# A change to a kernel

A Trainium2 kernel in raw Bass. Each change is traced through the code before it is run; then its result is given, and at the end why.

## The inputs

From the reference program:

~~~python
kernel_name = 'mk_seq_preln_d1_jaxref_r8_cba4a3'
~~~

The reference program's inputs, by name, type and shape:

~~~text
L0_attn_x: float32 [8, 512, 128]
L0_attn_Wq: float32 [128, 128]
L0_attn_Wk: float32 [128, 128]
L0_attn_Wv: float32 [128, 128]
L0_attn_Wo: float32 [128, 128]
L0_attn_gn_weight: float32 [128]
L0_attn_gn_bias: float32 [128]
L0_ffn_n1_w: float32 [128]
L0_ffn_n2_w: float32 [128]
L0_ffn_wq: float32 [128, 128]
L0_ffn_wk: float32 [128, 128]
L0_ffn_wv: float32 [128, 128]
L0_ffn_wo: float32 [128, 128]
L0_ffn_qn_w: float32 [8]
L0_ffn_kn_w: float32 [8]
L0_ffn_gate_w: float32 [4, 128]
L0_ffn_e0_up: float32 [256, 128]
L0_ffn_e0_down: float32 [128, 256]
L0_ffn_e1_w1: float32 [256, 128]
L0_ffn_e1_w2: float32 [256, 128]
L0_ffn_e1_down: float32 [128, 256]
L0_ffn_e2_l1: float32 [256, 128]
L0_ffn_e2_l2: float32 [256, 256]
L0_ffn_e2_l3: float32 [256, 256]
L0_ffn_e2_l4: float32 [128, 256]
L0_ffn_e3_down: float32 [128, 128]
L0_ffn_e3_up: float32 [256, 128]
L0_ffn_e3_out: float32 [128, 256]
~~~

## The kernel

This version passes the check below. Parts that the changes do not touch are left out, as marked.

~~~python
import numpy as np
from contextlib import ExitStack
import concourse.bass as bass
from concourse import mybir
B, T, C = 8, 512, 128
H, D = 16, 8
NT = T // 128
G, J = 4, 4
SW = 32
SHIFT = 3 * D
M0 = 32
CM = C - M0
E = 4
HID = 256
EPS_LN, EPS_RMS = 1e-5, 1.1920929e-07
NEG = -1e30
FMAX = float(np.finfo(np.float32).max)
RSQRT_SEED = 0x5F3759DF
PROJECTION = ("t_id", "w_qkv1")
ROTATION = ("t_cos", "t_sin", "t_state", "t_g128")
NH = J // 2
CH = C
GK = NT * NH
LAG = 2 * GK
FIRST, LAST = -2, B + 2
WEIGH_AT = {5: (-1, 2, 0), 9: (-1, 2, 1), 13: (-1, 3, 0), 17: (-1, 3, 1), 21: (0, 0, 0), 25: (0, 0, 1), 29: (0, 1, 0)}
MT_AT = {1: (-1, 3), 9: (0, 0), 17: (0, 1), 25: (0, 2)}
NF = 8
SIDE_UNITS = {
    0: [(1, "SC00"), (1, "SC01"), (0, "S200"), (0, "S201"), (-2, "G0"), (-2, "U0"), (1, "SC02"), (1, "SC03")],
    1: [(1, "SC10"), (1, "SC11"), (0, "S202"), (0, "S203"), (-2, "G1"), (-2, "U1"), (1, "SC12"), (1, "SC13")],
    2: [(-2, "L10"), (-2, "L11"), (-2, "D3")],
    3: [(1, "SC20"), (1, "SC21"), (-2, "L20"), (1, "SC22"), (1, "SC23"), (-2, "L21")],
# ... lines 34 to 66 left out
}
SPLIT2_AT = {29: (1, 0, 1), 30: (1, 1, 2), 31: (1, 2, 4), 32: (0, 0, 2), 33: (0, 2, 4)}
SPLIT1_AT = {20: (1, 0, 2), 21: (1, 2, 4), 22: (0, 0, 1), 24: (0, 1, 2), 26: (0, 2, 3), 28: (0, 3, 4)}
FILLED = []
for it in range(FIRST, LAST):
    for place in sorted(SIDE_UNITS):
        FILLED += [(name, it + off) for off, name in SIDE_UNITS[place] if 0 <= it + off < B]
UNIT = {u: i for i, u in enumerate(FILLED)}
def tables():
# ... lines 76 to 92 left out
    return {
# ... lines 94 to 101 left out
        "t_first": np.tile((np.arange(E)[None, :] < np.arange(E)[:, None]).astype(f).reshape(1, E * E), (128, 1)),
    }
def build(nc, A):
    f32, f32r, bf16, i32 = mybir.dt.float32, mybir.dt.float32r, mybir.dt.bfloat16, mybir.dt.int32
    ALU, ACT, AX = mybir.AluOpType, mybir.ActivationFunctionType, mybir.AxisListType
    ctx = ExitStack()
    with ctx:
        def sb(name, shape, dt=f32):
            return ctx.enter_context(nc.sbuf_tensor(name, shape, dt))
        def pb(name, shape):
            return ctx.enter_context(nc.psum_tensor(name, shape, f32))
        def sem(name):
            return ctx.enter_context(nc.semaphore(name))
# ... lines 115 to 140 left out
        stack_k = sb("stack_k", [128, NT, H, SW])
        qs1 = sb("qs1", [128, G, T], f32r)
        ks1 = sb("ks1", [128, G, T], f32r)
        qs = sb("qs", [128, 2, G, T], f32r)
        ks = sb("ks", [128, 2, G, T], f32r)
        state = sb("state", [128, 3, C])
        qT = sb("qT", [128, T])
        p = sb("p", [128, J * 128 * (4 + 3 + 2 + 1)])
        PE_AT = [0, 2048, 3584, 4608, 5120]
# ... lines 150 to 159 left out
        h0 = sb("h0", [128, 2, T])
# ... lines 161 to 168 left out
        def stacked(s, t):
            return stack_q[t // 2][:, t % 2] if s == 0 else stack_k[:, t]
# ... lines 171 to 190 left out
        def counted(name, gain=1):
            s = sem(name)
            gains[s] = gain
            return s
# ... lines 195 to 200 left out
        consts_cleared = sem("consts_cleared")
        side_filled = sem("side_filled")
        m_filled = counted("m_filled", G * GK)
        max_read = counted("max_read", G * GK)
        e_filled = counted("e_filled", G * GK)
        exp_done = counted("exp_done", G * GK)
        exp_masked = counted("exp_masked", G * GK)
# ... lines 208 to 221 left out
        low1_ready = counted("low1_ready", 4)
        copied1_a = counted("copied1_a", G)
        copied1_b = counted("copied1_b", G)
        state_read = counted("state_read")
        state_ready = counted("state_ready", 2)
# ... lines 227 to 242 left out
        q2_weighted = counted("q2_weighted")
        low2_k = counted("low2_k")
        low2_q = counted("low2_q", 2)
        copied2_a = counted("copied2_a", G)
        copied2_b = counted("copied2_b", G)
        v2_laid = counted("v2_laid")
        n2_read = counted("n2_read", 2)
# ... lines 250 to 267 left out
        def count(s, b, n):
            return b * gains[s] + n
        def on(b):
            return 0 <= b < B
        def bc(ap, n):
            return ap.unsqueeze(len(ap.shape)).broadcast_to(list(ap.shape) + [n])
        SIDE_READ = {"N20": (n2_read, 1), "N21": (n2_read, 2), "AO": (aoT_ready, 1), "WO2": (y_ready, 1), "XF": (xfT_ready, 1),
# ... lines 275 to 280 left out
        for g in range(G):
            for s in range(2):
                SIDE_READ[f"S1{s}{g}"] = ((copied1_a, copied1_b)[g % 2], 2 * (1 - s) + g // 2 + 1)
                SIDE_READ[f"S2{s}{g}"] = ((copied2_a, copied2_b)[g % 2], 2 * (1 - s) + g // 2 + 1)
        for t in range(NT):
            SIDE_READ[f"DN{t}"] = (down_read, t + 1)
# ... lines 287 to 291 left out
        def scores_at(it, k):
            g, i = (2 + k // GK) % G, k % GK
            return (it - 1 if k < LAG else it), g, i // NH, i % NH
        def pieces(ap, blocks=NT):
            return ap.rearrange("p (t c) -> p t c", t=blocks)
        block = ctx.enter_context(nc.Block())
        @block.tensor
        def _(pe):
            def side(name, b):
                n = UNIT[name, b]
                if n >= len(px):
                    prev, pb_ = FILLED[n - len(px)]
                    s, c = SIDE_READ[prev]
                    pe.wait_ge(s, count(s, pb_, c))
                return px[n % len(px)]
            def transposed(dst, src):
                for t in range(NT):
                    last = nc.tensor.transpose(dst[:, t * 128:(t + 1) * 128], src(t), ident[:])
                last.then_inc(side_filled, 1)
            def maxima(b, k):
                g, qt, hp = k // GK, k % GK // NH, k % NH
                if k == 0:
                    pe.wait_ge(copied2_a, count(copied2_a, b, G))
                    pe.wait_ge(copied2_b, count(copied2_b, b, G))
                if count(max_read, b, k) > 0:
                    pe.wait_ge(max_read, count(max_read, b, k))
                n = 128 * qt
                for i in range(2):
                    rows = slice(SW * (2 * hp + i), SW * (2 * hp + i) + SHIFT)
                    nc.tensor.matmul(mb[:, i, 0:n + 128], qs[rows, b % 2, g, n:n + 128], ks[rows, b % 2, g, 0:n + 128],
                                     start=True, stop=False, skip_group_check=True)
                for i in range(2):
                    last = nc.tensor.matmul(mb[:, i, n:n + 128], idb[:], negb[:], start=False, stop=True, skip_group_check=True)
                last.then_inc(m_filled, 1)
            def exponents(it, k):
# ... lines 327 to 335 left out
                for i in range(2):
                    rows = slice(SW * (2 * hp + i), SW * (2 * hp + i) + SHIFT + 1)
                    last = nc.tensor.matmul(eb[:, i, 0:n], ks[rows, b % 2, g, 128 * kt:128 * kt + 128],
                                            qs[rows, b % 2, g, 128 * kt:T], start=True, stop=True)
                last.then_inc(e_filled, 1)
            def weigh(b, g, half):
                if not on(b):
# ... lines 343 to 360 left out
            def maxima_transposed(b, g):
                dst = side(f"MT{g}", b)
                pe.wait_ge(max_read, count(max_read, b, GK * (g + 1)))
                nc.tensor.transpose(dst[0:J * NT, 0:128], mneg[:, g].rearrange("p j t -> p (j t)"), ident[:])\
                    .then_inc(side_filled, 1)
            def retained_scores(b, t, pair):
                if t == 0 and pair == (0, 1):
                    pe.wait_ge(copied1_a, count(copied1_a, b, G))
                    pe.wait_ge(copied1_b, count(copied1_b, b, G))
                at = slice(128 * t, 128 * t + 128)
                dst = [side(f"SC{t}{j}", b) for j in pair]
                for g in range(G):
                    for j in pair:
                        rows = slice(SW * j, SW * j + SHIFT)
                        last = nc.tensor.matmul(dst[j % 2][:, 128 * g:128 * g + 128], ks1[rows, g, at], qs1[rows, g, at],
                                                start=True, stop=True)
                        if g == G - 1:
                            last.then_inc(side_filled, 1)
            def retain(b, t):
                at = slice(128 * t, 128 * t + 128)
# ... lines 381 to 396 left out
            def output(dst, src, w, n):
                for t in range(NT):
                    last = nc.tensor.matmul(dst[:, t * n:(t + 1) * n], src[:, t * 128:(t + 1) * 128], w[:], start=True, stop=True)
                last.then_inc(side_filled, 1)
            def qkv(name, b, t, src, w):
                dst = side(name, b)
                nc.tensor.matmul(dst[:, 0:3 * C], src[:, 128 * t:128 * t + 128], w[:], start=True, stop=True)\
                    .then_inc(side_filled, 1)
            def split(b, layer, s, g0, g1):
                for g in range(g0, g1):
                    transposed(side(f"S{layer}{s}{g}", b), lambda t: stacked(s, t)[:, J * g:J * g + J, :].rearrange("p j s -> p (j s)"))
            def up(name, b, w, m, src, blocks=1):
                dst = side(name, b)
                n = w.shape[-1] // blocks
                for k in range(blocks):
                    last = nc.tensor.matmul(dst[:, :], w[:, k * n + m * 128:k * n + (m + 1) * 128], src(k),
                                            start=k == 0, stop=k == blocks - 1)
                last.then_inc(side_filled, 1)
            def experts(b, place, half=None):
                whole = lambda k: xfT[:, :]
# ... lines 417 to 439 left out
            def down(b, t):
                if t == 0:
                    pe.wait_ge(h_ready, count(h_ready, b, 13))
                    pe.wait_ge(h1_ready, count(h1_ready, b, 2))
                dst = side(f"DN{t}", b)
                for e, (h, w) in enumerate(((h0, "w_dn0"), (h1, "w_dn1"), (hA, "w_dn2"), (h3, "w_dn3"))):
                    for k in range(2):
                        last = nc.tensor.matmul(dst[:, e * CM:(e + 1) * CM], h[:, k, t * 128:(t + 1) * 128],
                                                ww[w][:, k * CM:(k + 1) * CM], start=k == 0, stop=k == 1)
                last.then_inc(side_filled, 1)
            def before(b, s):
                if s == 1:
                    dst = side("N1", b)
                    pe.wait_ge(outT_ready, count(outT_ready, b, 1))
                    output(dst, chT, centre, C)
                if s == 7:
                    dst = side("ON", b)
                    pe.wait_ge(nat_ready, count(nat_ready, b, 1))
                    transposed(dst, lambda t: nat[:, t, :])
                if s == 8:
                    dst = side("WO1", b)
                    pe.wait_ge(onT_ready, count(onT_ready, b, 1))
                    output(dst, chT, wo1, C)
                if s == 14:
                    dst = side("H", b)
                    pe.wait_ge(nat_ready, count(nat_ready, b, 2))
                    transposed(dst, lambda t: nat[:, t, :])
                if s in (15, 16, 17, 18):
                    pe.wait_ge(hT_ready, count(hT_ready, b, 1))
                    qkv(f"Q2{s - 15}", b, s - 15, chT, w2)
                if s in SPLIT2_AT:
                    n, g0, g1 = SPLIT2_AT[s]
                    pe.wait_ge(high2_ready, count(high2_ready, b, 2 - n))
                    if n:
                        pe.wait_ge(low2_k, count(low2_k, b, 1))
                    else:
                        pe.wait_ge(low2_q, count(low2_q, b, 2))
                    split(b, 2, n, g0, g1)
            def lead(b, s):
                if s == 3:
                    dst = side("XN", b)
                    pe.wait_ge(xn_ready, count(xn_ready, b, 1))
                    transposed(dst, lambda t: xn[:, t, :])
                if s in (9, 10, 11, 12):
                    pe.wait_ge(xnT_ready, count(xnT_ready, b, 1))
                    qkv(f"Q1{s - 9}", b, s - 9, xnT, w1)
                if s == 17:
                    dst = side("QT", b)
                    pe.wait_ge(qk1_ready, count(qk1_ready, b, 1))
                    transposed(dst, lambda t: qk[:, 0, t, :])
                if s == 19:
                    dst = side("ST", b)
                    for t in range(NT - 1):
                        values = v1x[:, t, SHIFT:SHIFT + H * SW].rearrange("p (h s) -> p h s", s=SW)[:, :, 0:D]
                        last = nc.tensor.matmul(dst[:, t * C:(t + 1) * C], qk[:, 1, t, :], values, start=True, stop=True)
                    last.then_inc(side_filled, 1)
                if s in SPLIT1_AT:
                    n, g0, g1 = SPLIT1_AT[s]
                    pe.wait_ge(high1_ready, count(high1_ready, b, 2 - n))
                    pe.wait_ge(low1_ready, count(low1_ready, b, 4 - 2 * n))
                    split(b, 1, n, g0, g1)
            def tail(b, s):
                if s in (13, 21):
                    x = (s - 13) // 8
                    dst = side(f"N2{x}", b)
                    pe.wait_ge(oT_ready, count(oT_ready, b, x + 1))
                    transposed(dst, lambda t: oT[:, x, t * 128:(t + 1) * 128])
                if s == 22:
                    dst = side("AO", b)
                    pe.wait_ge(n2_read, count(n2_read, b, 2))
                    transposed(dst, lambda t: nat2[:, t, :])
                if s == 23:
                    dst = side("WO2", b)
                    pe.wait_ge(aoT_ready, count(aoT_ready, b, 1))
                    output(dst, aoT, wo2, CM)
                if s == 30:
                    dst = side("XF", b)
                    pe.wait_ge(xf_ready, count(xf_ready, b, 1))
                    transposed(dst, lambda t: nat2[:, t, :])
                if s == 31:
                    dst = side("GATE", b)
                    pe.wait_ge(xfT_ready, count(xfT_ready, b, 1))
                    output(dst, xfT, ww["w_gate"], E)
            pe.wait_ge(projection_loaded, 16 * len(PROJECTION))
            pe.wait_ge(pool_cleared, 1)
            for it in range(FIRST, LAST):
# ... lines 526 to 528 left out
                for place in range(NF):
# ... lines 530 to 537 left out
                    else:
                        if on(it + 1):
                            retained_scores(it + 1, t, (0, 1))
                        if place in (0, 1) and on(it):
                            before(it, G * GK + place)
                        if on(it - 2):
                            experts(it - 2, place, 0)
# ... lines 545 to 548 left out
                for s in range(G * GK):
# ... lines 550 to 557 left out
                    if on(it + 1):
                        before(it + 1, s)
                    if s in MT_AT and on(it + MT_AT[s][0]):
                        maxima_transposed(it + MT_AT[s][0], MT_AT[s][1])
# ... lines 562 to 566 left out
        def _(act):
            A_ = nc.scalar.activation
            def side(name, b):
                act.wait_ge(side_filled, UNIT[name, b] + 1)
                return px[UNIT[name, b] % len(px)]
            def exponents(it, k):
                b, g, kt, hp = scores_at(it, k)
                if not on(b):
                    return
                i8 = GK * g + NH * kt + hp
                act.wait_ge(e_filled, count(e_filled, b, i8 + 1))
                if hp == 0:
                    visits = count(weighed, b, 2 * g - 2 + (1 if kt < 2 else 2))
                    if visits > 0:
                        act.wait_ge(weighed, visits)
                    if g == 2 and on(b + 2):
                        act.wait_ge(retained, count(retained, b + 2, NT))
                n = T - 128 * kt
                A_(p2[kt][:, 2 * hp:2 * hp + 2, :], eb[:, :, 0:n], ACT.Exp, scale=float(D) ** -0.5).then_inc(exp_done, 1)
            def unmasked(b, t, j):
                src = side(f"SC{t}{j}", b)
                if j == 1:
                    if on(b - 2):
                        act.wait_ge(weighed, count(weighed, b - 2, 3 + min(t, 1)))
                    if t >= 2:
                        act.wait_ge(retained, count(retained, b, t - 1))
                A_(p1[:, t % 2, j], src[:, :], ACT.Copy).then_inc(p1_copied, 1)
            def hidden(name, b, dst, func):
                src = side(name, b)
                A_(dst, src[:, :], func).then_inc(h_ready, 1)
            def experts(b, place, half=None):
                halves = (0, 1) if half is None else (half,)
                if place in (0, 1):
                    hidden(f"G{place}", b, sil[:, place, :], ACT.Silu)
                if place == 2:
                    if on(b + 2):
                        act.wait_ge(low2_k, count(low2_k, b + 2, 1))
                        act.wait_ge(low2_q, count(low2_q, b + 2, 2))
                        act.wait_ge(side_filled, UNIT["S203", b + 2] + 1)
                    hidden("L10", b, hA[:, 0, :], ACT.Gelu)
                    hidden("L11", b, hA[:, 1, :], ACT.Gelu)
                    hidden("D3", b, h3a, ACT.Gelu)
                if place == 3:
                    act.wait_ge(h1_ready, count(h1_ready, b, 2))
                    for m in halves:
                        hidden(f"L2{m}", b, hB[:, m, :], ACT.Gelu)
                if place == 4:
                    for m in range(2):
                        hidden(f"U3{m}", b, h3[:, m, :], ACT.Gelu)
                if place == 5:
                    for m in halves:
                        hidden(f"L3{m}", b, hA[:, m, :], ACT.Gelu)
                if place == 6:
                    for m in range(2):
                        hidden(f"U0{m}", b, h0[:, m, :], ACT.Gelu)
            def down(b, t):
                src = side(f"DN{t}", b)
                if t == 0:
                    act.wait_ge(wts_ready, count(wts_ready, b, 1))
                    if b:
                        act.wait_ge(out_ready, count(out_ready, b, 0))
                for e in range(E):
                    i = A_(weighted[:, t, e, :], src[:, e * CM:(e + 1) * CM], ACT.Copy, scale=wts[:, t, e:e + 1])
                i.then_inc(down_read, 1)
            def before(b, s):
                if s == 0:
                    act.wait_ge(retained, count(retained, b, NT))
                    A_(chT[:, :], po[:, :], ACT.Copy).then_inc(outT_ready, 1)
                if s == 1:
                    src = side("N1", b)
                    A_(o1[:].rearrange("p t c -> p (t c)"), src[:, :], ACT.Copy)
                    A_(hB[:, 0, :], src[:, :], ACT.Square).then_inc(o1_squared, 1)
                if s == 7:
                    src = side("ON", b)
                    A_(chT[:, :], src[:, :], ACT.Identity, scale=ww["w_gn"][:, 0:1], bias=ww["w_gn"][:, 1:2])\
                        .then_inc(onT_ready, 1)
                if s == 14:
                    src = side("H", b)
                    A_(chT[:, :], src[:, :], ACT.Copy, scale=ww["w_n12"][:, 0:1]).then_inc(hT_ready, 1)
                if s in (15, 16, 17, 18):
                    t = s - 15
                    src = side(f"Q2{t}", b)
                    if t == 0 and on(b + 1):
                        act.wait_ge(sin_ready, count(sin_ready, b + 1, 2))
                        act.wait_ge(cos_ready, count(cos_ready, b + 1, 1))
                    A_(raw[:, t, :], src[:, 0:2 * C], ACT.Copy)
                    A_(v2[:, t, :], src[:, 2 * C:3 * C], ACT.Copy).then_inc(raw2_ready, 1)
                if s == 27:
                    act.wait_ge(k2_normed, count(k2_normed, b, 1))
                    high(1).then_inc(high2_ready, 1)
                if s == 29:
                    act.wait_ge(q2_weighted, count(q2_weighted, b, 1))
                    high(0).then_inc(high2_ready, 1)
                if s in SPLIT2_AT:
                    n, g0, g1 = SPLIT2_AT[s]
                    if b >= 2:
                        act.wait_ge(e_filled, count(e_filled, b - 2, G * GK))
                    for g in range(g0, g1):
                        src = side(f"S2{n}{g}", b)
                        A_((qs, ks)[n][:, b % 2, g, :], src[:, :], ACT.Copy).then_inc((copied2_a, copied2_b)[g % 2], 1)
            def high(s):
                step = (1, 2)[s]
                for m in range(2):
                    src = qk[:, s, 2 * m:2 * m + 2, :].rearrange("p t (h d) -> p (t h) d", d=D)
                    dst = (stack_q[m] if s == 0 else stack_k[:, 2 * m:2 * m + 2]).rearrange("p t h s -> p (t h) s")
                    part = dst[:, :, 0:SHIFT].rearrange("p a (r d) -> p a r d", d=D)[:, :, 0:step + 1:step, :]
                    i = A_(part.bitcast(f32r), src.unsqueeze(2).broadcast_to([128, 2 * H, 2, D]), ACT.Copy)
                return i
            def lead(b, s):
                if s == 3:
                    src = side("XN", b)
                    A_(xnT[:, :], src[:, :], ACT.Copy).then_inc(xnT_ready, 1)
                if s in (9, 10, 11, 12):
                    t = s - 9
                    src = side(f"Q1{t}", b)
                    A_(raw[:, t, :], src[:, 0:2 * C], ACT.Copy)
                    values = v1x[:, t, SHIFT:SHIFT + H * SW].rearrange("p (h s) -> p h s", s=SW)[:, :, 0:D]
                    A_(values, src[:, 2 * C:3 * C].rearrange("p (h d) -> p h d", d=D), ACT.Copy).then_inc(raw1_ready, 1)
                if s == 17:
                    src = side("QT", b)
                    A_(qT[:, :], src[:, :], ACT.Copy).then_inc(qT_ready, 1)
                if s == 18:
                    high(1).then_inc(high1_ready, 1)
                if s == 19:
                    high(0).then_inc(high1_ready, 1)
                if s in SPLIT1_AT:
                    n, g0, g1 = SPLIT1_AT[s]
                    for g in range(g0, g1):
                        src = side(f"S1{n}{g}", b)
                        A_((qs1, ks1)[n][:, g, :], src[:, :], ACT.Copy).then_inc((copied1_a, copied1_b)[g % 2], 1)
            def tail(b, s):
                if s == 22:
                    src = side("AO", b)
                    A_(aoT[:, :], src[:, :], ACT.Copy).then_inc(aoT_ready, 1)
                if s in (25, 26):
                    act.wait_ge(y_ready, count(y_ready, b, 1))
                    if b:
                        act.wait_ge(out_ready, count(out_ready, b, 0))
                    for t in (0, 1) if s == 25 else (2, 3):
                        i = A_(weighted[:, t, 0:2, 0:C // 2], z[:, b % 3, t, :].rearrange("p (e c) -> p e c", e=2), ACT.Square, accum_out=gsum[:, t:t + 1])
                    i.then_inc(ysq_ready, 1)
                if s == 30:
                    src = side("XF", b)
                    A_(xfT[:, :], src[:, :], ACT.Copy, scale=ww["w_n12"][:, 1:2]).then_inc(xfT_ready, 1)
                if s == G * GK:
                    act.wait_ge(logits_ready, count(logits_ready, b, 1))
                    A_(gl[:, 3], gl[:, 2], ACT.Exp).then_inc(gexp_ready, 1)
            def maxima_transposed(b, g):
                src = side(f"MT{g}", b)
                if b:
                    act.wait_ge(shift_ready[g], count(shift_ready[g], b, 0))
                A_(mT[0:J * NT, g, :], src[0:J * NT, 0:128], ACT.Copy).then_inc(mT_ready, 1)
            act.wait_ge(rotation_loaded, 16 * len(ROTATION))
            act.wait_ge(pool_cleared, 1)
            for it in range(FIRST, LAST):
                if it == FIRST + 1:
                    act.wait_ge(consts_made, 1)
                    act.wait_ge(loaded, 16 * (len(ww) + 7 - len(PROJECTION + ROTATION)))
                for place in range(NF):
                    t = {0: 0, 1: 1, 3: 2, 5: 3}.get(place)
                    if place == 3 and on(it - 2):
                        tail(it - 2, G * GK)
                    if t is not None and on(it + 1):
                        unmasked(it + 1, t, 1)
                    if place in (0, 1) and on(it):
                        before(it, G * GK + place)
                    if on(it - 2):
                        experts(it - 2, place, 0 if place in (3, 5) else None)
                    if t is not None and on(it + 1):
                        unmasked(it + 1, t, 3)
                    if on(it - 2) and place in (3, 5):
                        experts(it - 2, place, 1)
                if on(it + 1):
                    before(it + 1, 0)
                for s in range(G * GK):
                    exponents(it, s)
                    if s in (1, 3, 5, 7) and on(it - 2):
                        down(it - 2, s // 2)
                    if s and on(it + 1):
                        before(it + 1, s)
                    if s in MT_AT and on(it + MT_AT[s][0]):
                        maxima_transposed(it + MT_AT[s][0], MT_AT[s][1])
                    if on(it + 2):
                        lead(it + 2, s)
                    if on(it - 1):
                        tail(it - 1, s)
        @block.vector
        def _(dve):
            V = nc.vector
            done = [0]
            def step(ins):
                ins.then_inc(dve_step, 1)
                done[0] += 1
                dve.wait_ge(dve_step, done[0])
            def side(name, b):
                dve.wait_ge(side_filled, UNIT[name, b] + 1)
                return px[UNIT[name, b] % len(px)]
            def halving(name):
                v, i, y, t = (a[:] for a in scratch[name])
                step(V.tensor_scalar(i, v.bitcast(i32), 1, None, ALU.logical_shift_right))
                step(V.tensor_scalar(y.bitcast(i32), i, -1, RSQRT_SEED, ALU.mult, ALU.add))
                newton(name)
            def newton(name):
                v, i, y, t = (a[:] for a in scratch[name])
                step(V.tensor_tensor(t, y, y, ALU.mult))
                step(V.scalar_tensor_tensor(t, t, -0.5, v, ALU.mult, ALU.mult))
                step(V.scalar_tensor_tensor(y, t, 1.5, y, ALU.add, ALU.mult))
            def moments(src, n):
                for t in range(NT):
                    i = V.bn_stats(stats[:, n, t, :], src[:, t, :])
                step(i)
                for t in range(NT):
                    i = V.bn_aggr(mv[:, n, t, :], stats[:, n, t, :])
                step(i)
            def maxima(b, k):
                g, qt, hp = k // GK, k % GK // NH, k % NH
                dve.wait_ge(m_filled, count(m_filled, b, k + 1))
                if k % GK == 0 and b:
                    dve.wait_ge(mT_ready, count(mT_ready, b - 1, g + 1))
                V.tensor_reduce(mneg[:, g, 2 * hp:2 * hp + 2, qt], mb[:, :, 0:128 * (qt + 1)], AX.X, ALU.max, negate=True)\
                    .then_inc(max_read, 1)
            def masked(b, t, j):
                src = side(f"SC{t}{j}", b)
                if j == 0:
                    if on(b - 2):
                        dve.wait_ge(weighed, count(weighed, b - 2, 3 + min(t, 1)))
                    if t >= 2:
                        dve.wait_ge(retained, count(retained, b, t - 1))
                V.tensor_tensor(p1[:, t % 2, j].rearrange("p (g n) -> p g n", g=G), src[:].rearrange("p (g n) -> p g n", g=G),
                                tri[:].unsqueeze(1).broadcast_to([128, G, 128]), ALU.mult).then_inc(p1_ready, 1)
            def take_output(b, x):
                dve.wait_ge(weighed, count(weighed, b, 4 * (x + 1)))
                V.tensor_copy(oT[:, x, :], po[:]).then_inc(oT_ready, 1)
            def experts(b, place):
                if place in (0, 1):
                    src = side(f"U{place}", b)
                    dve.wait_ge(h_ready, count(h_ready, b, 1 + place))
                    V.tensor_tensor(h1[:, place, :], src[:], sil[:, place, :], ALU.mult).then_inc(h1_ready, 1)
                if place == 6:
                    router(b)
            def logits(b):
                src = side("GATE", b)[:, 0:NT * E].rearrange("p (t e) -> p t e", e=E)
                V.tensor_scalar(gl[:, 0], src, 0.0, FMAX, ALU.max, ALU.min)
                V.tensor_scalar(gl[:, 1], src, 0.0, -FMAX, ALU.min, ALU.max).then_inc(logits_read, 1)
                dve.wait_ge(logits_read, count(logits_read, b, 1))
                step(V.tensor_tensor(gl[:, 4], gl[:, 0], gl[:, 1], ALU.add))
                step(V.tensor_reduce(bsum[:, 0, :], gl[:, 4], AX.X, ALU.max))
                V.tensor_tensor(gl[:, 2], gl[:, 4], bc(bsum[:, 0, :], E), ALU.subtract).then_inc(logits_ready, 1)
            def router(b):
# ... lines 816 to 821 left out
                V.tensor_tensor(beats[:, 0], pf, pe_, ALU.is_gt)
                step(V.tensor_tensor(beats[:, 1], pf, pe_, ALU.is_ge))
                step(V.tensor_tensor(beats[:, 2], beats[:, 1], beats[:, 0], ALU.subtract))
                first = ww["t_first"][:].unsqueeze(1).broadcast_to([128, NT, E * E])
                flat = lambda k: beats[:, k].rearrange("p t e f -> p t (e f)")
                step(V.tensor_tensor(flat(1), flat(2), first, ALU.mult))
                step(V.tensor_tensor(flat(2), flat(0), flat(1), ALU.add))
                step(V.tensor_reduce(gl[:, 6], beats[:, 2], AX.X, ALU.add))
                step(V.tensor_scalar(gl[:, 7], gl[:, 6], 1.5, None, ALU.is_lt))
                step(V.tensor_tensor(gl[:, 6], gl[:, 7], gl[:, 5], ALU.mult))
                step(V.tensor_reduce(bsum[:, 0, :], gl[:, 6], AX.X, ALU.add))
                step(V.tensor_scalar(bsum[:, 1, :], bsum[:, 0, :], 1e-8, None, ALU.add))
                step(V.reciprocal(bsum[:, 2, :], bsum[:, 1, :]))
                if b:
                    dve.wait_ge(down_read, count(down_read, b, 0))
                V.tensor_tensor(wts[:], gl[:, 6], bc(bsum[:, 2, :], E), ALU.mult).then_inc(wts_ready, 1)
            def before(b, s):
                rv, _, ry, _ = scratch["norm1"]
                if s == 2:
                    dve.wait_ge(o1_squared, count(o1_squared, b, 1))
                    step(V.tensor_reduce(red[:], hB[:, 0, :].rearrange("p (h d) -> p h d", d=D), AX.X, ALU.add))
                    step(V.tensor_scalar(rv[:], red[:], 1.0 / D, EPS_LN, ALU.mult, ALU.add))
                if s == 3:
                    halving("norm1")
                if s in (4, 5):
                    newton("norm1")
                if s == 6:
                    V.tensor_tensor(nat[:].rearrange("p t (h d) -> p (t h) d", d=D), o1[:].rearrange("p t (h d) -> p (t h) d", d=D),
                                    bc(ry[:], D), ALU.mult).then_inc(nat_ready, 1)
                if s == 9:
                    if b >= 3:
                        dve.wait_ge(base_ready, count(base_ready, b - 3, 1))
                    src = side("WO1", b)
                    V.tensor_tensor(x1[:, b % 3], x_in[:, b % 2], pieces(src[:]), ALU.add).then_inc(x1_ready, 1)
                    dve.wait_ge(x1_ready, count(x1_ready, b, 1))
                    if b:
                        dve.wait_ge(z_ready, count(z_ready, b, 0))
                    moments(x1[:, b % 3], 1)
                rv, ry = scratch["pre"]
                if s == 10:
                    step(V.tensor_scalar(rv[:, 0:NT], mv[:, 1, :, 1], EPS_LN, None, ALU.add))
                    V.scalar_tensor_tensor(rv[:, NT:2 * NT], rv[:, 0:NT], EPS_RMS, mv[:, 1, :, 1], ALU.mult, ALU.add)\
                        .then_inc(var_ready["pre"], 1)
                if s == 12:
                    dve.wait_ge(root_ready["pre"], count(root_ready["pre"], b, 1))
                    for t in range(NT):
                        i = V.tensor_scalar(nat[:, t, :], x1[:, b % 3, t, :], mv[:, 1, t, 0:1], ry[:, NT + t:NT + t + 1],
                                            ALU.subtract, ALU.mult)
                    i.then_inc(nat_ready, 1)
                rv, _, ry, _ = scratch["norm2"]
                if s in (19, 22):
                    m = (s - 19) // 3
                    dve.wait_ge(sq2_ready, count(sq2_ready, b, m + 1))
                    i = V.tensor_reduce(red2[:, 64 * m:64 * m + 64],
                                        sq[:, 2 * m:2 * m + 2, :].rearrange("p t (h d) -> p (t h) d", d=D),
                                        AX.X, ALU.add)
                    if m:
                        step(i)
                        step(V.tensor_scalar(rv[:], red2[:], 1.0 / D, EPS_RMS, ALU.mult, ALU.add))
                if s == 23:
                    halving("norm2")
                if s in (24, 25):
                    newton("norm2")
                if s in (26, 27):
                    if s == 26 and on(b + 1):
                        dve.wait_ge(low1_ready, count(low1_ready, b + 1, 4))
                    for n in (27 - s,):
                        V.tensor_tensor(qk[:, n].rearrange("p t (h d) -> p t h d", d=D),
                                        raw[:, :, n * C:n * C + C].rearrange("p t (h d) -> p t h d", d=D),
                                        bc(ry[:].rearrange("p (t s h) -> p t s h", t=NT, s=2)[:, :, n, :], D), ALU.mult)\
                            .then_inc((q2_normed, k2_normed)[n], 1)
                if s == 28:
                    dve.wait_ge(high2_ready, count(high2_ready, b, 1))
                    V.tensor_tensor(stack_k[:, :, :, D:2 * D].bitcast(f32r), qk[:, 1].rearrange("p t (h d) -> p t h d", d=D),
                                    stack_k[:, :, :, 0:D], ALU.subtract).then_inc(low2_k, 1)
            def lead(b, s):
                rv, ry = scratch["lead"]
                if s == 3 - NF:
                    dve.wait_ge(x_loaded, count(x_loaded, b, 16))
                    moments(x_in[:, b % 2], 0)
                if s == 4 - NF:
                    V.tensor_scalar(rv[:], mv[:, 0, :, 1], EPS_LN, None, ALU.add).then_inc(var_ready["lead"], 1)
                if s == 6 - NF:
                    dve.wait_ge(root_ready["lead"], count(root_ready["lead"], b, 1))
                    for t in range(NT):
                        i = V.tensor_scalar(xn[:, t, :], x_in[:, b % 2, t, :], mv[:, 0, t, 0:1], ry[:, t:t + 1],
                                            ALU.subtract, ALU.mult)
                    i.then_inc(xn_ready, 1)
                if s in (11, 13):
                    m = (s - 11) // 2
                    dve.wait_ge(raw1_ready, count(raw1_ready, b, 2 * m + 2))
                    tt = slice(2 * m, 2 * m + 2)
                    halves = lambda ap, k: ap.rearrange("p t (h d) -> p t h d", d=D)[:, :, :, 4 * k:4 * k + 4]
                    for k in range(2):
                        i = V.tensor_tensor(halves(sq[:, tt, :], k), halves(raw[:, tt, :], 1 - k), halves(sin_t[:, tt, :], k), ALU.mult)
                    i.then_inc(sin_ready, 1)
                if s == 20:
                    src = side("ST", b)
                    V.tensor_tensor(state[:], pieces(src[:, 0:3 * C], 3), ww["t_state"][:].unsqueeze(1).broadcast_to([128, 3, C]),
                                    ALU.mult).then_inc(state_read, 1)
                    dve.wait_ge(state_read, count(state_read, b, 1))
                    for t in (1, 2):
                        V.scalar_tensor_tensor(state[:, t, :], state[:, t - 1, :], ww["t_g128"][:, 0:1], state[:, t, :],
                                               ALU.mult, ALU.add).then_inc(state_ready, 1)
                        dve.wait_ge(state_ready, count(state_ready, b, t))
            def tail(b, s):
                if s == 18:
                    take_output(b, 1)
                if s in (14, 21):
                    x = (s - 14) // 7
                    src = side(f"N2{x}", b)[:].rearrange("p (a e) -> p a e", e=2 * D)
                    step(V.reciprocal(rcp[:, x, :], src[:, :, D]))
                    V.tensor_tensor(nat2[:, :, 64 * x:64 * x + 64].rearrange("p t (s d) -> p t s d", d=D),
                                    src[:, :, 0:D].rearrange("p (t s) d -> p t s d", t=NT),
                                    bc(rcp[:, x, :].rearrange("p (t s) -> p t s", t=NT), D), ALU.mult).then_inc(n2_read, 1)
                if s == 24:
                    src = side("WO2", b)
                    dve.wait_ge(z_ready, count(z_ready, b, NT))
                    V.tensor_tensor(z[:, b % 3, :, M0:C], z[:, b % 3, :, M0:C], pieces(src[:, 0:NT * CM]), ALU.add)\
                        .then_inc(y_ready, 1)
                rv, ry = scratch["tail"]
                if s == 27:
                    dve.wait_ge(ysq_ready, count(ysq_ready, b, 2))
                    V.tensor_scalar(rv[:], gsum[:], 1.0 / C, EPS_RMS, ALU.mult, ALU.add).then_inc(var_ready["tail"], 1)
                if s == 29:
                    dve.wait_ge(root_ready["tail"], count(root_ready["tail"], b, 1))
                    for t in range(NT):
                        i = V.tensor_scalar(nat2[:, t, :], z[:, b % 3, t, :], ry[:, t:t + 1], None, ALU.mult)
                    i.then_inc(xf_ready, 1)
                if s == G * GK:
                    logits(b)
            dve.wait_ge(rotation_loaded, 16 * len(ROTATION))
            for it in range(FIRST, LAST):
                if it == FIRST + 1:
                    dve.wait_ge(loaded, 16 * (len(ww) + 7 - len(PROJECTION + ROTATION)))
                    dve.wait_ge(masks_loaded, 16)
                    V.tensor_copy(idb[:], ident[:])
                    V.tensor_copy(negb[:], p[:, 0:128])
                    V.tensor_tensor(wqk[:], ww["w_qk"][:, 0:D], ww["w_qk"][:, D:2 * D], ALU.mult).then_inc(consts_made, 1)
                    dve.wait_ge(consts_made, 1)
                for place in range(NF):
                    t = {0: 0, 1: 1, 3: 2, 5: 3}.get(place)
                    if place == 0 and on(it - 2):
                        tail(it - 2, G * GK)
                    if t is not None and on(it + 1):
                        masked(it + 1, t, 0)
                    if place == 1 and on(it - 1):
                        take_output(it - 1, 0)
                    if on(it - 2):
                        experts(it - 2, place)
                    if t is not None and on(it + 1):
                        masked(it + 1, t, 2)
                    if on(it + 2):
                        lead(it + 2, place - NF)
                for s in range(G * GK):
                    if on(it):
                        maxima(it, s)
                    if on(it + 1):
                        before(it + 1, s)
                    if on(it + 2):
                        lead(it + 2, s)
                    if on(it - 1):
                        tail(it - 1, s)
        @block.gpsimd
        def _(pool):
            Q = nc.gpsimd
            def exponents(it, k):
                b, g, kt, hp = scores_at(it, k)
                if not on(b):
                    return
                i8 = GK * g + NH * kt + hp
                pool.wait_ge(exp_done, count(exp_done, b, i8 + 1))
                diag = p2[kt][:, 2 * hp:2 * hp + 2, 0:128]
                Q.affine_select(out=diag, in_=diag, compare_op=ALU.is_ge, fill=0.0, base=0, pattern=[[0, 2], [1, 128]],
                                channel_multiplier=-1).then_inc(exp_masked, 1)
            def masked(b, t):
                for n in range(2):
                    pool.wait_ge(p1_copied, count(p1_copied, b, 2 * t + n + 1))
                    part = p1[:, t % 2, 2 * n + 1].rearrange("p (g n) -> p g n", g=G)
                    Q.affine_select(out=part, in_=part, compare_op=ALU.is_ge, fill=0.0, base=0, pattern=[[0, G], [1, 128]],
                                    channel_multiplier=-1).then_inc(p1_masked, 1)
            def down(b, t):
                pool.wait_ge(down_read, count(down_read, b, t + 1))
                Q.tensor_tensor(weighted[:, t, 0:2, :], weighted[:, t, 0:2, :], weighted[:, t, 2:4, :], ALU.add)\
                    .then_inc(sum_step, 1)
                pool.wait_ge(sum_step, count(sum_step, b, 2 * t + 1))
                Q.tensor_tensor(weighted[:, t, 0, :], weighted[:, t, 0, :], weighted[:, t, 1, :], ALU.add)\
                    .then_inc(sum_step, 1)
                pool.wait_ge(sum_step, count(sum_step, b, 2 * t + 2))
                Q.tensor_tensor(yout[:, t, M0:C], yout[:, t, M0:C], weighted[:, t, 0, :], ALU.add).then_inc(out_ready, 1)
            def root(b, name):
                rv, ry = scratch[name]
                pool.wait_ge(var_ready[name], count(var_ready[name], b, 1))
                Q.tensor_tensor(ry[:], rv[:], mhalf[:].broadcast_to([128, rv.shape[1]]), ALU.pow).then_inc(root_ready[name], 1)
            def before(b, s):
                if s == 10:
                    if b:
                        pool.wait_ge(z_ready, count(z_ready, b, 0))
                    root(b, "pre")
                    pool.wait_ge(root_ready["pre"], count(root_ready["pre"], b, 1))
                if s in (G * GK + 2, G * GK + 6):
                    if s == G * GK + 2 and b >= 3:
                        pool.wait_ge(ysq_ready, count(ysq_ready, b - 3, 2))
                        pool.wait_ge(xf_ready, count(xf_ready, b - 3, 1))
                    for t in (0, 1) if s == G * GK + 2 else (2, 3):
                        Q.tensor_scalar(z[:, b % 3, t, :], x1[:, b % 3, t, :], mv[:, 1, t, 0:1], scratch["pre"][1][:, t:t + 1],
                                        ALU.subtract, ALU.mult).then_inc(z_ready, 1)
                if s in (17, 19):
                    m = (s - 17) // 2
                    if on(b + 1):
                        pool.wait_ge(qk1_ready, count(qk1_ready, b + 1, 1))
                    pool.wait_ge(raw2_ready, count(raw2_ready, b, 2 * m + 2))
                    tt = slice(2 * m, 2 * m + 2)
                    Q.tensor_tensor(sq[:, tt, :], raw[:, tt, :], raw[:, tt, :], ALU.mult).then_inc(sq2_ready, 1)
                if s == 28:
                    pool.wait_ge(q2_normed, count(q2_normed, b, 1))
                    part = qk[:, 0].rearrange("p t (h d) -> p t h d", d=D)
                    Q.tensor_tensor(part, part, wqk[:].unsqueeze(1).unsqueeze(1).broadcast_to([128, NT, H, D]), ALU.mult)\
                        .then_inc(q2_weighted, 1)
                if s == 29:
                    pool.wait_ge(high2_ready, count(high2_ready, b, 2))
                    low(0, low2_q)
                if s == 21:
                    if b >= 2:
                        pool.wait_ge(weighed, count(weighed, b - 2, 2 * G))
                    values = v2x[:, b % 2, :, 2 * D:2 * D + H * SW].rearrange("p t (h s) -> p t h s", s=SW)[:, :, :, 0:D]
                    Q.tensor_copy(values, v2[:].rearrange("p t (h d) -> p t h d", d=D)).then_inc(v2_laid, 1)
            def low(s, ready):
                at = (2 * D, D)[s]
                for m in range(2):
                    st = (stack_q[m] if s == 0 else stack_k[:, 2 * m:2 * m + 2]).rearrange("p t h s -> p (t h) s")
                    Q.tensor_tensor(st[:, :, at:at + D].bitcast(f32r),
                                    qk[:, s, 2 * m:2 * m + 2, :].rearrange("p t (h d) -> p (t h) d", d=D),
                                    st[:, :, 0:D], ALU.subtract).then_inc(ready, 1)
            def lead(b, s):
                if s == 4 - NF:
                    root(b, "lead")
                if s == 14:
                    pool.wait_ge(raw1_ready, count(raw1_ready, b, NT))
                    pool.wait_ge(sin_ready, count(sin_ready, b, 2))
                    if on(b - 2):
                        pool.wait_ge(low2_k, count(low2_k, b - 2, 1))
                        pool.wait_ge(low2_q, count(low2_q, b - 2, 2))
                    Q.tensor_tensor(qk.rearrange("p s t c -> p t s c"), raw.rearrange("p t (s c) -> p t s c", s=2),
                                    cos_t.rearrange("p t (s c) -> p t s c", s=2), ALU.mult).then_inc(cos_ready, 1)
                if s == 15:
                    pool.wait_ge(cos_ready, count(cos_ready, b, 1))
                    pool.wait_ge(sin_ready, count(sin_ready, b, 2))
                    Q.tensor_tensor(qk.rearrange("p s t c -> p t s c"), qk.rearrange("p s t c -> p t s c"),
                                    sq.rearrange("p t (s c) -> p t s c", s=2), ALU.add).then_inc(qk1_ready, 1)
                if s in (18, 20):
                    n = (20 - s) // 2
                    pool.wait_ge(high1_ready, count(high1_ready, b, 2 - n))
                    low(n, low1_ready)
            def tail(b, s):
                if s == 27:
                    root(b, "tail")
                if s == 30:
                    pool.wait_ge(y_ready, count(y_ready, b, 1))
                    if b:
                        pool.wait_ge(out_stored, count(out_stored, b, 0))
                    Q.tensor_tensor(yout[:], x1[:, b % 3], z[:, b % 3], ALU.add).then_inc(base_ready, 1)
                    pool.wait_ge(base_ready, count(base_ready, b, 1))
# ... lines 1085 to 1101 left out
            for it in range(FIRST, LAST):
                if it == FIRST + 1:
                    pool.wait_ge(consts_made, 1)
                for place in range(NF):
                    if place in (0, 1, 3, 5) and on(it + 1):
                        masked(it + 1, {0: 0, 1: 1, 3: 2, 5: 3}[place])
                    if on(it):
                        before(it, G * GK + place)
                    if on(it + 2):
                        lead(it + 2, place - NF)
                for s in range(G * GK):
# ... lines 1113 to 1115 left out
                    if on(it + 1):
                        before(it + 1, s)
                    if on(it + 2):
                        lead(it + 2, s)
# ... lines 1120 to 1122 left out
        def _(sp):
            x_v = A["x"].rearrange("b (t p) c -> b p t c", p=128)
            out_v = A["out"].rearrange("b (t p) c -> b p t c", p=128)
            def load(b):
                if b:
                    sp.wait_ge(xn_ready, count(xn_ready, b - 1, 1))
                if b >= 2:
                    sp.wait_ge(x1_ready, count(x1_ready, b - 2, 1))
                sp.dma_start(x_in[:, b % 2], x_v[b]).then_inc(x_loaded, 16)
            def shift(b, g):
                sp.wait_ge(mT_ready, count(mT_ready, b, g + 1))
                for j in range(J):
                    sp.dma_start(qs[SW * j + SHIFT:SW * j + SHIFT + 1, b % 2, g, :].bitcast(f32),
                                 mT[NT * j:NT * j + NT, g, :].bitcast(f32)).then_inc(shift_ready[g], 16)
            def store(b):
                sp.wait_ge(out_ready, count(out_ready, b, NT))
                sp.dma_start(out_v[b], yout[:]).then_inc(out_stored, 16)
# ... lines 1140 to 1162 left out
def kernel(**inputs):
# ... lines 1164 to 1167 left out
    I = {k: _np.asarray(v) for k, v in inputs.items()}
# ... lines 1169 to 1171 left out
    def blocks(m, n=None):
        m = m if n is None else m[:, n:]
        return m.reshape(-1, 128, m.shape[1]).transpose(1, 0, 2).reshape(128, -1)
# ... lines 1175 to 1194 left out
    for name, v in arrays.items():
        v = _np.ascontiguousarray(v)
        send[name + "_dram"] = v
        A[name] = nc.dram_tensor(name + "_dram", v.shape, _mybir.dt.from_np(v.dtype), kind="ExternalInput").ap()
    A["out"] = nc.dram_tensor("out_dram", (B, T, C), _mybir.dt.float32, kind="ExternalOutput").ap()
# ... lines 1200 to 1203 left out
~~~

## The check

Each version is built for the chip and then run in the instruction-level simulator with its race detector on. The run must end, and the outputs must be finite and agree with the reference within bounds. A version can fail by a data race, a semaphore race, a deadlock, NaN or inf, wrong values, a read of memory that it has not written, or a refusal by the build. The simulator fills memory that was never written with NaN and refuses most reads of bytes that still belong to an earlier tile.

## Change 1, to the kernel above

~~~diff
--- before.py
+++ after.py
@@ -661,9 +661,9 @@
                     n, g0, g1 = SPLIT2_AT[s]
                     if b >= 2:
                         act.wait_ge(e_filled, count(e_filled, b - 2, G * GK))
-                    for g in range(g0, g1):
+                    for g in range(g0 + g0 % 2, g1, 2):
                         src = side(f"S2{n}{g}", b)
-                        A_((qs, ks)[n][:, b % 2, g, :], src[:, :], ACT.Copy).then_inc((copied2_a, copied2_b)[g % 2], 1)
+                        A_((qs, ks)[n][:, b % 2, g, :], src[:, :], ACT.Copy).then_inc(copied2_a, 1)
             def high(s):
                 step = (1, 2)[s]
                 for m in range(2):
@@ -691,9 +691,9 @@
                     high(0).then_inc(high1_ready, 1)
                 if s in SPLIT1_AT:
                     n, g0, g1 = SPLIT1_AT[s]
-                    for g in range(g0, g1):
+                    for g in range(g0 + g0 % 2, g1, 2):
                         src = side(f"S1{n}{g}", b)
-                        A_((qs1, ks1)[n][:, g, :], src[:, :], ACT.Copy).then_inc((copied1_a, copied1_b)[g % 2], 1)
+                        A_((qs1, ks1)[n][:, g, :], src[:, :], ACT.Copy).then_inc(copied1_a, 1)
             def tail(b, s):
                 if s == 22:
                     src = side("AO", b)
@@ -894,8 +894,20 @@
                     dve.wait_ge(high2_ready, count(high2_ready, b, 1))
                     V.tensor_tensor(stack_k[:, :, :, D:2 * D].bitcast(f32r), qk[:, 1].rearrange("p t (h d) -> p t h d", d=D),
                                     stack_k[:, :, :, 0:D], ALU.subtract).then_inc(low2_k, 1)
+                if s in SPLIT2_AT:
+                    n, g0, g1 = SPLIT2_AT[s]
+                    if b >= 2:
+                        dve.wait_ge(e_filled, count(e_filled, b - 2, G * GK))
+                    for g in range(g0 + 1 - g0 % 2, g1, 2):
+                        src = side(f"S2{n}{g}", b)
+                        V.tensor_copy((qs, ks)[n][:, b % 2, g, :], src[:, :]).then_inc(copied2_b, 1)
             def lead(b, s):
                 rv, ry = scratch["lead"]
+                if s in SPLIT1_AT:
+                    n, g0, g1 = SPLIT1_AT[s]
+                    for g in range(g0 + 1 - g0 % 2, g1, 2):
+                        src = side(f"S1{n}{g}", b)
+                        V.tensor_copy((qs1, ks1)[n][:, g, :], src[:, :]).then_inc(copied1_b, 1)
                 if s == 3 - NF:
                     dve.wait_ge(x_loaded, count(x_loaded, b, 16))
                     moments(x_in[:, b % 2], 0)
@@ -965,6 +977,8 @@
                         tail(it - 2, G * GK)
                     if t is not None and on(it + 1):
                         masked(it + 1, t, 0)
+                    if place in (0, 1) and on(it):
+                        before(it, G * GK + place)
                     if place == 1 and on(it - 1):
                         take_output(it - 1, 0)
                     if on(it - 2):
~~~

### Trace

1. The hunks, in order.
 - ACT `before`, `SPLIT2_AT`: ScalarE now copies only even g from `px` into `qs`/`ks`, with increments on `copied2_a`.
 - ACT `lead`, `SPLIT1_AT`: the same for `qs1`/`ks1`, with `copied1_a`.
 - DVE `before`: VectorE copies odd g of layer 2 after a wait on `e_filled`, with `copied2_b`.
 - DVE `lead`: VectorE copies odd g of layer 1, at the top of the function, with `copied1_b`.
 - DVE place loop: `before(it, G * GK + place)` is called for places 0 and 1, between `masked(it + 1, t, 0)` and `take_output`.

2. Ranges, even and odd. `SPLIT1_AT`:
 - 20 (1,0,2): 0 / 1
 - 21 (1,2,4): 2 / 3
 - 22 (0,0,1): 0 / none
 - 24 (0,1,2): none / 1
 - 26 (0,2,3): 2 / none
 - 28 (0,3,4): `range(4,4,2)` is empty / 3

 `SPLIT2_AT`:
 - 29: 0 / none
 - 30: none / 1
 - 31: 2 / 3
 - 32: 0 / 1
 - 33: 2 / 3

 Every (s, g) is copied exactly once. Each of the four semaphores gains 4 per batch, keys first, so `2 * (1 - s) + g // 2 + 1` still names the right copy. Each semaphore now has a single incrementing engine.

3. Operands. `V.tensor_copy` reads a PSUM bank [128, 512] and writes an f32r SBUF slice of the same shape. The Trainium skill's PSUM page lets VectorE read PSUM, with at most one tensor input from there, and there is one. Other VectorE instructions already write f32r outputs.

4. Does VectorE overwrite `qs`/`ks` while they are being read? Batch b shares a slot with b-2. `dve.wait_ge(e_filled, count(e_filled, b - 2, G * GK))` covers the exponent matmuls, and the maxima of b-2 come earlier on TensorE, whose matmuls complete in program order. For `qs1`/`ks1`, `retained_scores(it + 1, ...)` precedes the transposes of `it + 2`, and `side` waits on `side_filled` from those transposes. The readers wait on both copy semaphores (`copied1_a` and `copied1_b`, `copied2_a` and `copied2_b`). These accesses are ordered.

5. Can DVE block the `px` rotation? `mb` and `eb` each span two banks and `po` one, which leaves at most three; the allocation is left out. At s=20 DVE takes S111 before ST, though ST was filled first. With ST = n, S110 = n+1 and S111 = n+2, three banks make S111 wait only for n-1 (Q23, read by ACT at s=18), so S111 gets filled and DVE then frees ST. At s=24 DVE takes S101 = m+1 before WO2 = m; S101 waits for m-2 (S100, read by ACT). With three banks there is no cycle here. With two there would be one, but the declaration is not printed.

6. Places 0 and 1. PE order is SC00, SC01, S200, S201, G0, U0, SC02, SC03. DVE order is SC00, S201, U0, SC02, which is monotone. At place 1 DVE waits for S203 ahead of `take_output(it - 1, 0)`. `masked` with t=1 has already waited for `weighed` 4 by then, so that output is complete. Where `retain` is issued is left out; nothing printed puts it before S203.

7. What else did the removed ACT reads order? Each `side(...)` on ACT was also a proof that PE had finished reading the stacks. `stacked` takes no batch and no layer: `stack_q` and `stack_k` serve layer 1 of `it + 2` and layer 2 of `it + 1` alike. The overwriters on ACT are the calls to `high`.
 - `high(1)` at s=27 overwrites `stack_k`. The last layer-1 reader is S113 at s=21, and ACT still waits for the later unit S100 at s=22. Closed.
 - `high(0)` at s=19 overwrites `stack_q`. The last layer-2 reader is S203 at place 1. ACT's wait for QT at s=17 comes after it in `side_filled`. Closed.
 - `high(0)` at s=29 overwrites `stack_q` for layer 2. The last layer-1 reader is S103, transposed by PE in `lead(it + 2, 28)`. Before the change ACT read S103 itself at s=28. Now ACT's loop at s=28 is `range(3 + 1, 4, 2)`, which is empty, so its last such wait is S102 at s=26.

8. Does another wait cover S103 before the `high(0)` at s=29? Take it = -1, where `before(0, 29)` and `lead(1, 28)` both run.
 - `exponents(-1, 28)` and `(-1, 29)` on ACT return at `if not on(b)`, since b = -1. No `e_filled` wait runs.
 - `tail(-2, ...)`, `down` and MT are all off.
 - `before(0, 28)` on ACT has no branch. At s=29 the only wait is `act.wait_ge(q2_weighted, count(q2_weighted, b, 1))`.
 - `q2_weighted` comes from Pool `before(0, 28)`, which waits for `q2_normed`, and that is incremented by DVE in `before(0, 27)`. DVE's own S103 wait is later, in `lead(1, 28)`. DVE's last earlier side unit is S101 at s=24.
 - Pool's printed waits in these steps name `high1_ready`, `raw2_ready` and the like, none of them produced after S103.

 So nothing on the chain implies that S103 has been transposed.

9. Do the bytes overlap? S103 reads `stacked(0, t)[:, 12:16, :]` for t = 0..3, all 32 columns of heads 12 to 15 in both `stack_q` tiles. `high(0)` has `step` 1, so it writes columns 0:16 of every head in both tiles. PE waits only for `high1_ready`, `low1_ready` and a free bank before S103; nothing makes the transposes come before the write. This is a write after read between TensorE and ScalarE with no order. The Trainium skill's architecture overview says that engines run in parallel and synchronise only through semaphores.

10. In later iterations an `e_filled` wait at s=29 might order it, depending on left-out PE lines, but it = -1 has no such wait. For layer 2, the `hA` writes and the `h3a` write behind them keep their explicit waits on `low2_k`, `low2_q` and S203, so they stay ordered.

11. Ranking. The certain fault is the unordered pair at it = -1: PE's S103 transposes of batch 1 reading `stack_q` against ACT's `high(0)` for batch 0. A cycle over `px` would need only two banks, which is less likely, and legality and counts are sound. Even if timing usually puts the transposes first, the order is not enforced, so the race detector is expected to report a data race on `stack_q`.

Verdict before the run: it fails with a data race (chance of passing: 6 in 100).

### Result

The version failed with a data race.

~~~text
RaceCondition: Single-core race (core 0)
WRITE(h0) without proper synchronization with prior op READ(h0) which is PE instruction #242, but this WRITE is only synchronized with PE instructions through #241.
Prior Instruction I-404 :  PE Matmult wait:S[copied1_a]>=7 out=[dt.float32@side2_set:[[512, 128], [1, 128]]] in=[dt.float32@sb_t_id_set:[[128, 128], [1, 128]], dt.float32@h0_set+384:[[1024, 128], [1, 128]]] start_tensor_calc=True stop_tensor_calc=True is_transpose=True tile_size=(128, 128) tile_position=(0, 0) 
Current Instruction I-6537 : ACT Activation wait:S[q2_weighted]>=1 out=[dt.float32r@h0_set:[[1024, 128], [32, 32], [1, 16]]] in=[dt.float32@hA_set:[[1024, 128], [8, 32], [0, 2], [1, 8]], 0, 1, 0] func=ActivationFunctionType.Copy 
~~~

## Trying a fix

Steps 7 to 9 found it: PE I-404, the S103 transpose, reads `h0_set+384`, the storage of `stack_q`; ACT I-6537, `high(0)`, overwrites it behind only `q2_weighted` >= 1, synchronized through #241, not #242. ACT must wait for S103's fill before that write.

~~~diff
--- before.py
+++ after.py
@@ -657,4 +657,6 @@
                 if s == 29:
                     act.wait_ge(q2_weighted, count(q2_weighted, b, 1))
+                    if on(b + 1):
+                        act.wait_ge(side_filled, UNIT["S103", b + 1] + 1)
                     high(0).then_inc(high2_ready, 1)
                 if s in SPLIT2_AT:
~~~

The increment for S103 follows its last transpose, so the wait orders all four reads before `high(0)`. TensorE issues S103 at s=28, ahead of its s=29 work, and ACT used to wait for it there, so a new cycle is unlikely. The guard matches `on(it + 2)`. The other stack overwrites still have later fills ahead of them. The remaining risk is a second race or a `px` cycle through left-out lines that this report hid. Chance of passing: 88 in 100.

The patched version passed the check.

The run confirms that the wait for S103 closes the reported race with no other fault shown; the patched version was not run on a chip. It is a cure: the wait counts the increment after S103's last transpose. It restores an order the original had and gives up none of the odd-g copies on DVE. "ACT must wait for S103's fill" allows another form: a wait on `copied1_b` for the fourth copy of batch `b + 1` implies that fill.

## Why change 1 failed

The rule is from the message and the Trainium skill's architecture overview: engines order themselves only through semaphores. A `side(...)` call does two jobs: its `side_filled` wait makes the bank readable, and it also proves that TensorE has finished reading the stacks behind that unit. Before change 1 ACT's own call for S103 at s=28 protected `high(0)` at s=29.

A chip could be harmed too: PE may read half-overwritten queries. Not run.

The trace in hindsight. Steps 7 to 9 decided it: the empty range at s=28, the missing link behind `q2_weighted`, and the overlapping bytes. The message confirms both batches and so the iteration.

Step 6 has one overstatement: "`masked` with t=1 has already waited for `weighed` 4". At it = 7 `on(it + 1)` is false, so `masked` does not run; only `take_output`'s own wait stands there.

Step 5's doubt closes: by the printed readers S100 to S103 are consecutive units in iteration -1, and S103 waits for S100's reading, so `px` has three banks. Its naming of S100 as m-2 rested on the left-out PE order of `lead` and `tail`; with the other order m-2 would be AO, which ACT reads too. The patched version, which keeps the DVE copies, shows no deadlock.

Step 7 says "The overwriters on ACT are the calls to `high`", which is incomplete: the message puts `stack_q[0]` in the buffer of `h0`, and ACT also writes `h0` at place 6. That write is ordered after the layer-2 readers by ACT's explicit wait for S203 at place 2, so the verdict stands.

Step 10 left later iterations open. The reported pair does not settle them, but the patched version has the wait in every iteration that has a batch `b + 1`, and it passed.

To carry over. When copies are moved from one engine to another, list each semaphore wait that leaves with them, and check whether a later access, on the old engine or on one that waits for it, relied on that wait for its order. Here it was a write that needed the transposes to have finished reading a shared stack.
